# A change to a kernel

A Trainium2 kernel in raw Bass for eight cores. Each change is traced through the code before it is run; then its result is given, and at the end why.

## The inputs

From the reference program:

~~~python
kernel_name = 'mk_seq_preln_d1_jaxref_1024_c8040d'
def setup_inputs(seed: int = 0):
    np.random.seed(seed)
    _w = jnp.asarray
    def _L0_attn_setup():
        import jax, jax.numpy as jnp
        import numpy as np
        HEAD = 8
        BLOCK = 64
        D_MODEL = 1024
        key = jax.random.key(seed)
        ks = jax.random.split(key, 9)
        d = D_MODEL
        s = 0.02
        return {'src': jax.random.normal(ks[0], (4, 4096, d), dtype=jnp.float32), 'Wq': jax.random.normal(ks[1], (d, d), dtype=jnp.float32) * s, 'bq': jax.random.normal(ks[2], (d,), dtype=jnp.float32) * s, 'Wk': jax.random.normal(ks[3], (d, d), dtype=jnp.float32) * s, 'bk': jax.random.normal(ks[4], (d,), dtype=jnp.float32) * s, 'Wv': jax.random.normal(ks[5], (d, d), dtype=jnp.float32) * s, 'bv': jax.random.normal(ks[6], (d,), dtype=jnp.float32) * s, 'Wo': jax.random.normal(ks[7], (d, d), dtype=jnp.float32) * s, 'bo': jax.random.normal(ks[8], (d,), dtype=jnp.float32) * s}
    _L0_attn_in = _L0_attn_setup()
    def _L0_ffn_setup():
        import jax, jax.numpy as jnp
        import numpy as np
        import math
        BETA = 0.9
        THRESHOLD = 1.0
        NUM_STEPS = 5
        ALPHA = 2.0
        @jax.custom_vjp
        def spike_fn(u):
            return (u > 0).astype(u.dtype)
        def _spike_fwd(u):
            return (spike_fn(u), u)
        def _spike_bwd(u, g):
            s = jnp.pi / 2.0 * ALPHA * u
            return (g * (ALPHA / 2.0) / (1.0 + s * s),)
        spike_fn.defvjp(_spike_fwd, _spike_bwd)
        key = jax.random.key(seed)
        k1, k2, k3 = jax.random.split(key, 3)
        n_embd = 1024
        x = jax.random.normal(k1, (4, 2048, n_embd), dtype=jnp.float32)
        W_fc = jax.random.normal(k2, (4 * n_embd, n_embd), dtype=jnp.float32) / math.sqrt(n_embd)
        W_proj = jax.random.normal(k3, (n_embd, 4 * n_embd), dtype=jnp.float32) / math.sqrt(4 * n_embd)
        return {'x': x, 'W_fc': W_fc, 'W_proj': W_proj}
    _L0_ffn_in = _L0_ffn_setup()
    _d = {
        "L0_attn_src": _L0_attn_in["src"],
        "L0_attn_Wq": _L0_attn_in["Wq"],
        "L0_attn_bq": _L0_attn_in["bq"],
        "L0_attn_Wk": _L0_attn_in["Wk"],
        "L0_attn_bk": _L0_attn_in["bk"],
        "L0_attn_Wv": _L0_attn_in["Wv"],
        "L0_attn_bv": _L0_attn_in["bv"],
        "L0_attn_Wo": _L0_attn_in["Wo"],
        "L0_attn_bo": _L0_attn_in["bo"],
        "L0_ffn_W_fc": _L0_ffn_in["W_fc"],
        "L0_ffn_W_proj": _L0_ffn_in["W_proj"],
    }
    _x0 = _d["L0_attn_src"]
    _d["L0_attn_src"] = jax.random.normal(jax.random.fold_in(jax.random.key(seed), 1), (8, 2048, 1024), dtype=_x0.dtype)
    del _x0
    return _d
~~~

## The kernel

This version passes the check below.

~~~python
from contextlib import ExitStack
import numpy as np
import concourse.bass as bass
import concourse.mybir as mybir
from concourse.bass_utils import run_bass_kernel_spmd
F32 = mybir.dt.float32
BF16 = mybir.dt.bfloat16
ALU = mybir.AluOpType
AX = mybir.AxisListType
ACT = mybir.ActivationFunctionType
T = 2048
D = 1024
F = 4096
DKS = float(128 ** (-0.5))
EPS = 1e-5
BETA = 0.9
THRESHOLD = 1.0
NUM_STEPS = 5
def spikes(y):
    f = np.float32
    mem, total = f(0.0), 0
    for _ in range(NUM_STEPS):
        reset = f(THRESHOLD) if mem - f(THRESHOLD) > 0 else f(0.0)
        mem = f(f(f(BETA) * mem) + y) - reset
        total += bool(mem - f(THRESHOLD) > 0)
    return total
def spike_levels():
    levels = []
    for k in range(1, NUM_STEPS + 1):
        lo, hi = np.float32(0.0), np.float32(4.0)
        while np.nextafter(lo, hi) < hi:
            mid = np.float32((np.float64(lo) + np.float64(hi)) / 2)
            if spikes(mid) >= k:
                hi = mid
            else:
                lo = mid
        levels.append(float(lo))
    return levels
def qkv_keys(p):
    keys = []
    for h in range(8):
        keys += [("q", p, h), ("k", p, h)]
    return keys + [("v", p, tt, half) for half in range(2) for tt in range(4)]
EARLY_UP = 21
def block_keys(b):
    return qkv_keys(b + 1) if b < 3 else [("up", 0, fc) for fc in range(EARLY_UP)]
def main_order():
    keys = []
    for b in range(-1, 4):
        keys += block_keys(b)
        if b >= 0:
            keys += [("o", b, tt, half) for tt in range(4) for half in range(2)]
    keys += [("up", 0, fc) for fc in range(EARLY_UP, 32)]
    for t in range(1, 4):
        keys += [("up", t, fc) for fc in range(32)]
    return {k: n for n, k in enumerate(keys)}
def ln_unit(b, s, first):
    if b <= 2 and s >= first and (s - first) % 4 == 0 and (s - first) // 4 < 4:
        return 4 * (b + 2) + (s - first) // 4
    return None
LN_STATS, LN_RSTD, LN_SCALE, LN_TURN = 2, 3, 4, 6
def turn_order():
    keys = [("x", i) for i in range(4)]
    for b in range(-1, 4):
        for s in range(len(block_keys(b))):
            if (i := ln_unit(b, s, LN_TURN)) is not None:
                keys.append(("x", i))
            if b >= 0 and s % 2 == 1 and 3 <= s <= 17:
                keys.append(("pt", b, (s - 3) // 2))
    keys += [("x", i) for i in range(20, 32)]
    return {k: n for n, k in enumerate(keys)}
def build_nc():
    nc = bass.Bass("TRN2", target_bir_lowering=False)
    x_h = nc.dram_tensor("x", [T, D], F32, kind="ExternalInput").ap()
    wq_h = nc.dram_tensor("Wq", [8, 128, 1024], F32, kind="ExternalInput").ap()
    wk_h = nc.dram_tensor("Wk", [8, 128, 1024], F32, kind="ExternalInput").ap()
    wv_h = nc.dram_tensor("Wv", [2, 128, 4096], F32, kind="ExternalInput").ap()
    wo_h = nc.dram_tensor("Wo", [128, 8192], F32, kind="ExternalInput").ap()
    bias_h = nc.dram_tensor("bqkv", [128, 24], F32, kind="ExternalInput").ap()
    bo_h = nc.dram_tensor("bo", [D], F32, kind="ExternalInput").ap()
    w1_h = nc.dram_tensor("Wfc", [8, 128, 4096], F32, kind="ExternalInput").ap()
    w2_h = nc.dram_tensor("Wpr", [8, 128, 4096], F32, kind="ExternalInput").ap()
    out_h = nc.dram_tensor("out", [T, D], F32, kind="ExternalOutput").ap()
    x2_h = nc.dram_tensor("x2", [T, D], F32, kind="Internal").ap()
    ctx = ExitStack()
    e = ctx.enter_context
    base = (nc.sbuf_base + 63) // 64 * 64
    def at(name, offset, cols, dtype):
        return nc.alloc_sbuf_tensor_at(name, [128, cols], dtype, offset=base + offset)
    W1A, WQ, WK, WV, WO = 0, 49152, 65536, 81920, 98304
    WORK = 114688
    wq_sb = at("wq_sb", WQ, 8192, BF16)
    wk_sb = at("wk_sb", WK, 8192, BF16)
    wv_sb = at("wv_sb", WV, 8192, BF16)
    wo_sb = at("wo_sb", WO, 8192, BF16)
    xnt = [at(f"xnt_{i}", WORK + 8192 * i, 4096, BF16) for i in range(2)]
    q_sb = at("q_sb", WORK + 16384, 4096, BF16)
    k_sb = at("k_sb", WORK + 24576, 4096, BF16)
    V_AT, ATTN_AT = WORK + 32768, WORK + 40960
    v_sb = at("v_sb", V_AT, 4096, BF16)
    attn_sb = at("attn_sb", ATTN_AT, 4096, BF16)
    p_sb = [at(f"p_sb_{i}", WORK + 57344 + 512 * i, 256, BF16) for i in range(8)]
    bo_sb = at("bo_sb", WORK + 61440, 1024, F32)
    h_sb = [at(f"h_sb_{i}", WORK + 1024 * i, 512, BF16) for i in range(32)]
    xn2t = [at("xn2t_0", WORK + 49152, 4096, BF16), at("xn2t_1", WORK + 57344, 4096, BF16)]
    w1_at = [W1A + 8192 * i for i in range(6)] + [WQ, WQ + 8192]
    w2_at = [WK, WK + 8192, WV, WV + 8192, V_AT, ATTN_AT, WO, WO + 8192]
    w1_sb = [at(f"w1_sb_{i}", a, 4096, BF16) for i, a in enumerate(w1_at)]
    w2_sb = [at(f"w2_sb_{i}", a, 4096, BF16) for i, a in enumerate(w2_at)]
    xl = [at(f"xl_{i}", WORK + 65536 + 4096 * i, 1024, F32) for i in range(2)]
    xr = [at(f"xr_{i}", WORK + 73728 + 4096 * i, 1024, F32) for i in range(4)]
    xn = [at(f"xn_{i}", WORK + 90112 + 2048 * i, 1024, BF16) for i in range(2)]
    e_sb = [at(f"e_sb_{i}", WORK + 94208 + 1024 * i, 256, F32) for i in range(2)]
    pt_sb = [at(f"pt_sb_{i}", WORK + 96256 + 512 * i, 256, BF16) for i in range(2)]
    acc_sb = at("acc_sb", WORK + 94208, 1024, BF16)
    SMALL = WORK + 97280
    ident = at("ident", SMALL, 128, BF16)
    bias_sb = at("bias_sb", SMALL + 256, 24, F32)
    bqs_sb = at("bqs_sb", SMALL + 352, 8, F32)
    eps_sb = at("eps_sb", SMALL + 384, 1, F32)
    stat = [at(f"stat_{i}", SMALL + 416 + 64 * i, 12, F32) for i in range(2)]
    mv = [at(f"mv_{i}", SMALL + 544 + 32 * i, 2, F32) for i in range(2)]
    lnv = [at(f"lnv_{i}", SMALL + 608 + 32 * i, 1, F32) for i in range(2)]
    rstd = [at(f"rstd_{i}", SMALL + 672 + 32 * i, 1, F32) for i in range(2)]
    nmax = at("nmax", SMALL + 736, 4, F32)
    ssum = at("ssum", SMALL + 768, 4, F32)
    rsum = at("rsum", SMALL + 800, 4, F32)
    ps_m = [e(nc.psum_tensor(f"ps_m{i}", [128, 512], F32)) for i in range(3)]
    ps_t = e(nc.psum_tensor("ps_t", [128, 1024], BF16))
    ps_y = [e(nc.psum_tensor(f"ps_y{i}", [128, 1024], F32)) for i in range(2)]
    ps_s = [ps_y[0][:, 0:512], ps_y[0][:, 512:1024]]
    ps_v = ps_y[1]
    def sem(name):
        return e(nc.semaphore(name))
    ld_xr = [sem(f"ld_xr{i}") for i in range(4)]
    ld_xl = [sem(f"ld_xl{i}") for i in range(2)]
    ld_bias, ld_bo, ld_wo = sem("ld_bias"), sem("ld_bo"), sem("ld_wo")
    ld_wq = [sem(f"ld_wq{i}") for i in range(8)]
    ld_wk = [sem(f"ld_wk{i}") for i in range(8)]
    ld_wv = [sem(f"ld_wv{i}") for i in range(2)]
    ld_w1 = [sem(f"ld_w1{i}") for i in range(8)]
    ld_w2 = [sem(f"ld_w2{i}") for i in range(8)]
    st_x2 = [sem(f"st_x2{i}") for i in range(4)]
    st_out = [sem(f"st_out{i}") for i in range(4)]
    st_last = sem("st_last")
    full_m = [sem(f"full_m{i}") for i in range(3)]
    free_m = [sem(f"free_m{i}") for i in range(3)]
    full_t, free_t = sem("full_t"), sem("free_t")
    full_s, free_s = sem("full_s"), sem("free_s")
    full_v, free_v = sem("full_v"), sem("free_v")
    full_y, free_y = sem("full_y"), sem("free_y")
    ac_ln, ac_rstd, ac_exp = sem("ac_ln"), sem("ac_rstd"), sem("ac_exp")
    ve_var, ve_xn, ve_p, ve_sq = sem("ve_var"), sem("ve_xn"), sem("ve_p"), sem("ve_sq")
    ve_bqs, ve_eps, ve_out = sem("ve_bqs"), sem("ve_eps"), sem("ve_out")
    ve_c = sem("ve_c")
    gp_id = sem("gp_id")
    main_no = main_order()
    turn_no = turn_order()
    levels = spike_levels()
    def bank(key):
        return ps_m[main_no[key] % 3]
    def filled(key):
        return full_m[main_no[key] % 3], main_no[key] // 3 + 1
    def emptied(key):
        return free_m[main_no[key] % 3], main_no[key] // 3 + 1
    def ln_source(i):
        if i < 4:
            return xr[i], (ld_xr[i], 16)
        return xl[i % 2], (ld_xl[i % 2], 16 * ((i - 4) // 2 + 1))
    def ln_target(i):
        return xnt[i // 4 % 2] if i < 16 else xn2t[i // 4 % 2]
    def tensor_program(E):
        def turn_free(key):
            if turn_no[key] > 0:
                E.wait_ge(free_t, turn_no[key])
        def turn_x(i):
            E.wait_ge(ve_xn, i + 1)
            if i == 0:
                E.wait_ge(gp_id, 2)
            turn_free(("x", i))
            for c in range(8):
                m = E.transpose(ps_t[:, c * 128:(c + 1) * 128],
                                xn[i % 2][:, c * 128:(c + 1) * 128], ident[:])
            m.then_inc(full_t, 1)
        def main_free(key):
            if main_no[key] >= 3:
                E.wait_ge(free_m[main_no[key] % 3], main_no[key] // 3)
        def q_or_k(key):
            kind, p, h = key
            w_sb, loaded = (wq_sb, ld_wq) if kind == "q" else (wk_sb, ld_wk)
            if h == 0 and kind == "q":
                E.wait_ge(free_t, turn_no[("x", 4 * p + 3)] + 1)
            if p == 0:
                E.wait_ge(loaded[h], 16)
            main_free(key)
            for c in range(8):
                k0 = h * 1024 + c * 128
                m = E.matmul(bank(key)[:], w_sb[:, k0:k0 + 128],
                             xnt[p % 2][:, c * 512:(c + 1) * 512],
                             start=(c == 0), stop=(c == 7))
            m.then_inc(filled(key)[0], 1)
        def v_group(key):
            _, p, tt, half = key
            if p == 0:
                E.wait_ge(ld_wv[half], 16)
            main_free(key)
            for c in range(8):
                k0 = half * 4096 + c * 512
                m = E.matmul(bank(key)[:],
                             xnt[p % 2][:, c * 512 + tt * 128:c * 512 + (tt + 1) * 128],
                             wv_sb[:, k0:k0 + 512], start=(c == 0), stop=(c == 7))
            m.then_inc(filled(key)[0], 1)
        def o_group(key):
            _, p, tt, half = key
            if tt == 0 and half == 0:
                E.wait_ge(free_v, 8 * p + 8)
                if p == 0:
                    E.wait_ge(ld_wo, 16)
            main_free(key)
            for h in range(8):
                k0 = h * 1024 + half * 512
                m = E.matmul(bank(key)[:], attn_sb[:, h * 512 + tt * 128:h * 512 + (tt + 1) * 128],
                             wo_sb[:, k0:k0 + 512], start=(h == 0), stop=(h == 7))
            m.then_inc(filled(key)[0], 1)
        def up_group(key):
            _, t, fc = key
            if fc == 0:
                E.wait_ge(free_t, turn_no[("x", 16 + 4 * t + 3)] + 1)
            if t == 0 and fc % 4 == 0:
                E.wait_ge(ld_w1[fc // 4], 16)
            main_free(key)
            for c in range(8):
                k0 = (fc % 4) * 1024 + c * 128
                m = E.matmul(bank(key)[:], w1_sb[fc // 4][:, k0:k0 + 128],
                             xn2t[t % 2][:, c * 512:(c + 1) * 512],
                             start=(c == 0), stop=(c == 7))
            m.then_inc(filled(key)[0], 1)
        def main(key):
            if key[0] in "qk":
                q_or_k(key)
            elif key[0] == "v":
                v_group(key)
            elif key[0] == "o":
                o_group(key)
            else:
                up_group(key)
        def scores(p, h):
            n = 8 * p + h
            E.wait_ge(*emptied(("q", p, h)))
            E.wait_ge(*emptied(("k", p, h)))
            if n >= 2:
                E.wait_ge(free_s, n - 1)
            for bl in range(8):
                m = E.matmul(
                    ps_s[n % 2][(bl // 4) * 64:(bl // 4) * 64 + 64,
                                (bl % 4) * 64:(bl % 4) * 64 + 64],
                    q_sb[:, h * 512 + bl * 64:h * 512 + (bl + 1) * 64],
                    k_sb[:, h * 512 + bl * 64:h * 512 + (bl + 1) * 64],
                    start=True, stop=True)
            m.then_inc(full_s, 1)
        def turn_p(p, h):
            E.wait_ge(ve_p, 8 * p + h + 1)
            turn_free(("pt", p, h))
            for i in range(2):
                m = E.transpose(ps_t[:, i * 128:(i + 1) * 128],
                                p_sb[h][:, i * 128:(i + 1) * 128], ident[:])
            m.then_inc(full_t, 1)
        def values(p, h):
            n = 8 * p + h
            E.wait_ge(free_t, turn_no[("pt", p, h)] + 1)
            if h % 4 == 0:
                E.wait_ge(*emptied(("v", p, 3, h // 4)))
            if n > 0:
                E.wait_ge(free_v, n)
            for bl in range(8):
                kb = (bl % 2) * 64
                p0 = (bl % 4) // 2 * 128 + (bl // 4) * 64
                o0 = (bl % 2) * 512 + (bl // 2) * 64
                v0 = (bl // 2) * 1024 + h * 128
                m = E.matmul(ps_v[:, o0:o0 + 64], v_sb[kb:kb + 64, v0:v0 + 128],
                             pt_sb[h % 2][kb:kb + 64, p0:p0 + 64], start=True, stop=True)
            m.then_inc(full_v, 1)
        def y_free(t, tt):
            n = 4 * t + tt
            if n == 0:
                E.wait_ge(free_s, 32)
            elif n == 1:
                E.wait_ge(free_v, 32)
            else:
                E.wait_ge(free_y, n - 1)
        def down_step(t, tt, fc, half):
            if tt == 0 and half == 0:
                E.wait_ge(ve_sq, 32 * t + fc + 1)
                if t == 0 and fc % 4 == 0:
                    E.wait_ge(ld_w2[fc // 4], 16)
            k0 = (fc % 4) * 1024 + half * 512
            return E.matmul(ps_y[tt % 2][:, half * 512:(half + 1) * 512],
                            h_sb[fc][:, tt * 128:(tt + 1) * 128],
                            w2_sb[fc // 4][:, k0:k0 + 512], start=(fc == 0), stop=(fc == 31))
        for i in range(4):
            turn_x(i)
        for b in range(-1, 4):
            for s, key in enumerate(block_keys(b)):
                if (i := ln_unit(b, s, LN_TURN)) is not None:
                    turn_x(i)
                if b >= 0 and s % 2 == 0 and s < 16:
                    scores(b, s // 2)
                if b >= 0 and s % 2 == 1 and 3 <= s <= 17:
                    turn_p(b, (s - 3) // 2)
                if b >= 0 and s % 2 == 1 and 5 <= s <= 19:
                    values(b, (s - 5) // 2)
                main(key)
            if b >= 0:
                for tt in range(4):
                    for half in range(2):
                        main(("o", b, tt, half))
        for fc in range(EARLY_UP, 32):
            main(("up", 0, fc))
        for t in range(4):
            if t > 0:
                for fc in range(32):
                    main(("up", t, fc))
            for tt in range(4):
                y_free(t, tt)
                if t == 3 and tt == 3:
                    for half in range(2):
                        for fc in range(32):
                            m = down_step(t, tt, fc, half)
                        m.then_inc(full_y, 1)
                    continue
                for fc in range(32):
                    if t < 3 and tt in (1, 2) and fc % 16 == 0:
                        turn_x(16 + 4 * (t + 1) + 2 * (tt - 1) + fc // 16)
                    for half in range(2):
                        m = down_step(t, tt, fc, half)
                m.then_inc(full_y, 1)
    def scalar_program(E):
        def ln_rstd(i):
            E.wait_ge(ve_var, i + 1)
            if i == 0:
                E.wait_ge(ve_eps, 1)
            E.activation(lnv[i % 2][:], mv[i % 2][:, 1:2], ACT.Ln,
                         bias=eps_sb[:, 0:1]).then_inc(ac_ln, 1)
            E.wait_ge(ac_ln, i + 1)
            E.activation(rstd[i % 2][:], lnv[i % 2][:], ACT.Exp, scale=-0.5).then_inc(ac_rstd, 1)
        def turn_copy(i):
            E.wait_ge(full_t, turn_no[("x", i)] + 1)
            dst = ln_target(i)[:].rearrange("p (c t) -> p c t", c=8)
            E.copy(dst[:, :, (i % 4) * 128:(i % 4 + 1) * 128],
                   ps_t[:].rearrange("p (c t) -> p c t", c=8)).then_inc(free_t, 1)
        def main(key):
            E.wait_ge(*filled(key))
            if key[0] == "q":
                h = key[2]
                if key == ("q", 0, 0):
                    E.wait_ge(ve_bqs, 1)
                    E.wait_ge(ld_bias, 16)
                m = E.activation(q_sb[:, h * 512:(h + 1) * 512], bank(key)[:], ACT.Identity,
                                 bias=bqs_sb[:, h:h + 1], scale=DKS)
            elif key[0] == "k":
                h = key[2]
                m = E.activation(k_sb[:, h * 512:(h + 1) * 512], bank(key)[:], ACT.Identity,
                                 bias=bias_sb[:, 8 + h:9 + h])
            else:
                m = E.activation(h_sb[key[2]][:], bank(key)[:], ACT.Relu)
            m.then_inc(emptied(key)[0], 1)
        def exps(p, h):
            n = 8 * p + h
            E.wait_ge(free_s, n + 1)
            E.activation(e_sb[n % 2][:], e_sb[n % 2][:], ACT.Exp).then_inc(ac_exp, 1)
        def store_x2(p, tt):
            for half in range(2):
                E.wait_ge(*emptied(("o", p, tt, half)))
            j = 4 * p + tt
            E.dma_start(out=x2_h[j * 128:(j + 1) * 128, :], in_=xr[tt][:]).then_inc(st_x2[tt], 16)
        def value_copy(p, h):
            E.wait_ge(full_v, 8 * p + h + 1)
            src = bass.AP(ps_v[:].tensor, 0, [[1024, 128], [512, 2], [64, 4], [1, 64]])
            dst = bass.AP(attn_sb[:].tensor, h * 512, [[4096, 128], [64, 2], [128, 4], [1, 64]])
            E.activation(dst, src, ACT.Identity,
                         bias=bias_sb[:, 16 + h:17 + h]).then_inc(free_v, 1)
        E.dma_start(out=bias_sb[:], in_=bias_h).then_inc(ld_bias, 16)
        ln_rstd(0)
        ln_rstd(1)
        turn_copy(0)
        ln_rstd(2)
        turn_copy(1)
        ln_rstd(3)
        turn_copy(2)
        turn_copy(3)
        for b in range(-1, 4):
            for s, key in enumerate(block_keys(b)):
                if (i := ln_unit(b, s, LN_TURN)) is not None:
                    turn_copy(i)
                if b >= 0 and s % 2 == 1 and 5 <= s <= 19:
                    value_copy(b, (s - 5) // 2)
                if key[0] != "v":
                    main(key)
                if b >= 0 and s % 2 == 0 and s < 16:
                    exps(b, s // 2)
                if (i := ln_unit(b, s, LN_RSTD)) is not None:
                    ln_rstd(i)
            if b >= 0:
                for tt in range(4):
                    store_x2(b, tt)
        for fc in range(EARLY_UP, 32):
            main(("up", 0, fc))
        for t in range(4):
            if t > 0:
                for fc in range(32):
                    main(("up", t, fc))
            if t < 3:
                i = 20 + 4 * t
                ln_rstd(i)
                ln_rstd(i + 1)
                turn_copy(i)
                ln_rstd(i + 2)
                turn_copy(i + 1)
                ln_rstd(i + 3)
                turn_copy(i + 2)
                turn_copy(i + 3)
    def vector_program(E):
        steps = 0
        def chained(instruction):
            nonlocal steps
            steps += 1
            instruction.then_inc(ve_c, 1)
            return steps
        def ln_stats(i):
            src, loaded = ln_source(i)
            E.wait_ge(*loaded)
            chained(E.bn_stats(stat[i % 2][:, 0:6], src[:, 0:512]))
            n = chained(E.bn_stats(stat[i % 2][:, 6:12], src[:, 512:1024]))
            E.wait_ge(ve_c, n)
            E.bn_aggr(mv[i % 2][:], stat[i % 2][:]).then_inc(ve_var, 1)
        def ln_scale(i):
            src, _ = ln_source(i)
            E.wait_ge(ac_rstd, i + 1)
            if i >= 2:
                E.wait_ge(full_t, turn_no[("x", i - 2)] + 1)
            E.tensor_scalar(xn[i % 2][:], src[:], mv[i % 2][:, 0:1], rstd[i % 2][:, 0:1],
                            ALU.subtract, ALU.mult).then_inc(ve_xn, 1)
        def softmax_shift(p, h):
            n = 8 * p + h
            s4 = ps_s[n % 2][:, 0:256].rearrange("p (g k) -> p g k", g=4)
            E.wait_ge(full_s, n + 1)
            c = chained(E.tensor_reduce(nmax[:], s4, AX.X, ALU.max, negate=True))
            E.wait_ge(ve_c, c)
            E.tensor_tensor(e_sb[n % 2][:].rearrange("p (g k) -> p g k", g=4), s4,
                            nmax[:].unsqueeze(2).broadcast_to([128, 4, 64]),
                            ALU.add).then_inc(free_s, 1)
        def softmax_scale(p, h):
            n = 8 * p + h
            e4 = e_sb[n % 2][:].rearrange("p (g k) -> p g k", g=4)
            E.wait_ge(ac_exp, n + 1)
            c = chained(E.tensor_reduce(ssum[:], e4, AX.X, ALU.add))
            E.wait_ge(ve_c, c)
            c = chained(E.reciprocal(rsum[:], ssum[:]))
            E.wait_ge(ve_c, c)
            E.tensor_tensor(p_sb[h][:].rearrange("p (g k) -> p g k", g=4), e4,
                            rsum[:].unsqueeze(2).broadcast_to([128, 4, 64]),
                            ALU.mult).then_inc(ve_p, 1)
        def p_copy(p, h):
            E.wait_ge(full_t, turn_no[("pt", p, h)] + 1)
            E.tensor_copy(pt_sb[h % 2][:], ps_t[:, 0:256]).then_inc(free_t, 1)
        def v_copy(key):
            _, p, tt, half = key
            E.wait_ge(*filled(key))
            v0 = tt * 1024 + half * 512
            E.tensor_copy(v_sb[:, v0:v0 + 512], bank(key)[:]).then_inc(emptied(key)[0], 1)
        def add_bo(p, tt):
            E.wait_ge(ld_xr[tt], 16 * (p + 1))
            if p == 0 and tt == 0:
                E.wait_ge(ld_bo, 16)
            return chained(E.tensor_tensor(xr[tt][:], xr[tt][:], bo_sb[:], ALU.add))
        def o_add(p, tt, added):
            E.wait_ge(ve_c, added)
            for half in range(2):
                key = ("o", p, tt, half)
                hs = slice(half * 512, (half + 1) * 512)
                E.wait_ge(*filled(key))
                E.tensor_tensor(xr[tt][:, hs], bank(key)[:], xr[tt][:, hs],
                                ALU.add).then_inc(emptied(key)[0], 1)
        def square(t, fc):
            E.wait_ge(*emptied(("up", t, fc)))
            E.tensor_tensor(h_sb[fc][:], h_sb[fc][:], h_sb[fc][:], ALU.mult).then_inc(ve_sq, 1)
        def spike_count(y, acc, x, before, last):
            if before > 0:
                E.wait_ge(ve_out, before)
            c = chained(E.tensor_single_scalar(acc, y, levels[0], ALU.is_gt))
            for level in levels[1:]:
                E.wait_ge(ve_c, c)
                m = E.scalar_tensor_tensor(acc, y, level, acc, ALU.is_gt, ALU.add)
                if level != levels[-1]:
                    c = chained(m)
            m.then_inc(free_y, 1)
            E.wait_ge(free_y, last)
            E.scalar_tensor_tensor(x, acc, 1.0 / NUM_STEPS, x, ALU.mult,
                                   ALU.add).then_inc(ve_out, 1)
        def outputs(t, tt):
            n = 4 * t + tt
            E.wait_ge(full_y, n + 1)
            E.wait_ge(ld_xr[tt], 16 * (5 + t))
            spike_count(ps_y[tt % 2][:], acc_sb[:], xr[tt][:], n, n + 1)
        E.memset(eps_sb[:], EPS).then_inc(ve_eps, 1)
        ln_stats(0)
        ln_stats(1)
        ln_scale(0)
        ln_stats(2)
        ln_scale(1)
        ln_stats(3)
        ln_scale(2)
        E.wait_ge(ld_bias, 16)
        E.tensor_single_scalar(bqs_sb[:], bias_sb[:, 0:8], DKS, ALU.mult).then_inc(ve_bqs, 1)
        ln_scale(3)
        for b in range(-1, 4):
            keys = block_keys(b)
            added = {}
            for s, key in enumerate(keys):
                if b >= 0 and s % 2 == 0 and s < 16:
                    softmax_shift(b, s // 2)
                if b >= 0 and s % 2 == 1 and 3 <= s <= 17:
                    p_copy(b, (s - 3) // 2)
                if b >= 0 and s % 2 == 1 and s < 16:
                    softmax_scale(b, s // 2)
                if (i := ln_unit(b, s, LN_SCALE)) is not None:
                    ln_scale(i)
                if (i := ln_unit(b, s, LN_STATS)) is not None:
                    ln_stats(i)
                if key[0] == "v":
                    v_copy(key)
                if b == 3 and s > 0:
                    square(0, s - 1)
                if b >= 0 and s >= len(keys) - 4:
                    tt = s - (len(keys) - 4)
                    added[tt] = add_bo(b, tt)
            if b == 3:
                square(0, EARLY_UP - 1)
            if b >= 0:
                for tt in range(4):
                    o_add(b, tt, added[tt])
        for fc in range(EARLY_UP, 32):
            square(0, fc)
        for t in range(4):
            if t > 0:
                outputs(t - 1, 3)
                for fc in range(32):
                    square(t, fc)
            if t < 3:
                i = 20 + 4 * t
                ln_stats(i)
                ln_stats(i + 1)
                ln_scale(i)
                ln_scale(i + 1)
                ln_stats(i + 2)
                outputs(t, 0)
                ln_scale(i + 2)
                ln_stats(i + 3)
                ln_scale(i + 3)
            else:
                outputs(t, 0)
            outputs(t, 1)
            outputs(t, 2)
        E.wait_ge(ld_xr[3], 16 * 8)
        for half in range(2):
            hs = slice(half * 512, (half + 1) * 512)
            E.wait_ge(full_y, 16 + half)
            spike_count(ps_y[1][:, hs], acc_sb[:, hs], xr[3][:, hs], 15, 16 + half)
    def gpsimd_program(E):
        def w_load(dst, src, done):
            E.dma_start(out=dst, in_=src).then_inc(done, 16)
        def store_out(t, tt):
            j = 4 * t + tt
            E.wait_ge(ve_out, j + 1)
            E.dma_start(out=out_h[j * 128:(j + 1) * 128, :], in_=xr[tt][:]).then_inc(st_out[tt], 16)
        def w1_load(i):
            w_load(w1_sb[i][:], w1_h[i], ld_w1[i])
        def w2_load(i):
            w_load(w2_sb[i][:], w2_h[i], ld_w2[i])
        E.iota(ident[:], [[1, 128]], base=0, channel_multiplier=-1,
               allow_small_or_imprecise_dtypes=True).then_inc(gp_id, 1)
        E.wait_ge(gp_id, 1)
        E.tensor_single_scalar(ident[:], ident[:], 0.0, ALU.is_equal).then_inc(gp_id, 1)
        E.wait_ge(ld_xr[1], 16)
        for h in range(8):
            hs = slice(h * 1024, (h + 1) * 1024)
            w_load(wq_sb[:, hs], wq_h[h], ld_wq[h])
            w_load(wk_sb[:, hs], wk_h[h], ld_wk[h])
        for half in range(2):
            w_load(wv_sb[:, half * 4096:(half + 1) * 4096], wv_h[half], ld_wv[half])
        E.wait_ge(*filled(("v", 0, 0, 0)))
        w_load(wo_sb[:], wo_h, ld_wo)
        for i in range(6):
            E.wait_ge(*filled(("v", i // 2 + 1, 0, 0) if i % 2 else ("q", i // 2 + 1, 4)))
            w1_load(i)
        E.wait_ge(*filled(("q", 3, 7)))
        w1_load(6)
        w1_load(7)
        E.wait_ge(*filled(("k", 3, 7)))
        w2_load(0)
        w2_load(1)
        E.wait_ge(*filled(("v", 3, 3, 1)))
        w2_load(2)
        w2_load(3)
        E.wait_ge(full_v, 32)
        w2_load(4)
        E.wait_ge(*filled(("o", 3, 3, 1)))
        w2_load(5)
        w2_load(6)
        w2_load(7)
        for t in range(3):
            for tt in range(4):
                store_out(t, tt)
    def sync_program(E):
        def rows(src, j):
            return src[j * 128:(j + 1) * 128, :]
        def xl_load(i):
            src = rows(x_h, i) if i < 16 else rows(x2_h, i - 16)
            if i >= 6:
                E.wait_ge(ve_xn, i - 1)
            if i >= 16:
                E.wait_ge(st_x2[i % 4], 16 * ((i - 16) // 4 + 1))
            E.dma_start(out=xl[i % 2][:], in_=src).then_inc(ld_xl[i % 2], 16)
        def xr_load(k, tt):
            src = rows(x_h, 4 * k + tt) if k < 4 else rows(x2_h, 4 * (k - 4) + tt)
            if 0 < k < 5:
                E.wait_ge(st_x2[tt], 16 * k)
            elif k > 4:
                E.wait_ge(st_out[tt], 16 * (k - 4))
            E.dma_start(out=xr[tt][:], in_=src).then_inc(ld_xr[tt], 16)
        for tt in range(4):
            xr_load(0, tt)
        E.wait_ge(ld_wk[0], 16)
        for i in range(4, 8):
            xl_load(i)
        E.dma_start(out=bo_sb[:], in_=bass.AP(bo_h.tensor, 0, [[0, 128], [1, 1024]])).then_inc(ld_bo, 16)
        xl_load(8)
        xl_load(9)
        for b in range(3):
            for i in (4 * b + 10, 4 * b + 11):
                xl_load(i)
            if b > 0:
                for tt in range(4):
                    xr_load(b, tt)
            for i in (4 * b + 12, 4 * b + 13):
                xl_load(i)
        for tt in range(4):
            xr_load(3, tt)
        for t in range(4):
            if 0 < t < 3:
                for i in (4 * t + 20, 4 * t + 21):
                    xl_load(i)
            for tt in range(4):
                xr_load(4 + t, tt)
            if t < 3:
                for i in (4 * t + 22, 4 * t + 23):
                    xl_load(i)
        for tt in range(3):
            E.wait_ge(ve_out, 13 + tt)
            E.dma_start(out=rows(out_h, 12 + tt), in_=xr[tt][:]).then_inc(st_last, 16)
        for half in range(2):
            hs = slice(half * 512, (half + 1) * 512)
            E.wait_ge(ve_out, 16 + half)
            E.dma_start(out=rows(out_h, 15)[:, hs], in_=xr[3][:, hs]).then_inc(st_last, 16)
        for tt in range(4):
            E.wait_ge(st_out[tt], 16 * 3)
        E.wait_ge(st_last, 16 * 5)
    with nc.Block() as block:
        @block.tensor
        def _(E):
            tensor_program(E)
        @block.vector
        def _(E):
            vector_program(E)
        @block.scalar
        def _(E):
            scalar_program(E)
        @block.gpsimd
        def _(E):
            gpsimd_program(E)
        @block.sync
        def _(E):
            sync_program(E)
    ctx.close()
    return nc
_NC_CACHE = None
def get_nc():
    global _NC_CACHE
    if _NC_CACHE is None:
        _NC_CACHE = build_nc()
    return _NC_CACHE
def kernel(L0_attn_src, L0_attn_Wq, L0_attn_bq, L0_attn_Wk, L0_attn_bk,
           L0_attn_Wv, L0_attn_bv, L0_attn_Wo, L0_attn_bo,
           L0_ffn_W_fc, L0_ffn_W_proj):
    nc = get_nc()
    def f32(a):
        return np.asarray(a, dtype=np.float32)
    def whole(a):
        return np.ascontiguousarray(a)
    x = f32(L0_attn_src)
    def by_head(w):
        return whole(f32(w).reshape(8, 128, 8, 128).transpose(2, 1, 0, 3).reshape(8, 128, 1024))
    wv = f32(L0_attn_Wv).reshape(8, 128, 2, 512).transpose(2, 1, 0, 3).reshape(2, 128, 4096)
    wo = f32(L0_attn_Wo).reshape(8, 128, 1024).transpose(1, 0, 2).reshape(128, 8192)
    bias = np.stack([f32(b).reshape(8, 128) for b in (L0_attn_bq, L0_attn_bk, L0_attn_bv)])
    w1 = f32(L0_ffn_W_fc).reshape(8, 4, 128, 8, 128).transpose(0, 4, 1, 3, 2).reshape(8, 128, 4096)
    w2 = f32(L0_ffn_W_proj).reshape(1024, 8, 4, 128).transpose(1, 3, 2, 0).reshape(8, 128, 4096)
    common = {
        "Wq": by_head(L0_attn_Wq),
        "Wk": by_head(L0_attn_Wk),
        "Wv": whole(wv),
        "Wo": whole(wo),
        "bqkv": whole(bias.transpose(2, 0, 1).reshape(128, 24)),
        "bo": whole(f32(L0_attn_bo)),
        "Wfc": whole(w1),
        "Wpr": whole(w2),
    }
    in_maps = [dict(common, x=whole(x[c])) for c in range(8)]
    res = run_bass_kernel_spmd(nc, in_maps, core_ids=list(range(8)))
    return np.stack([res.results[c]["out"] for c in range(8)], axis=0)
~~~

## The check

Each version is built for the chip and then run in the instruction-level simulator with its race detector on. The run must end, and the outputs must be finite and agree with the reference within bounds. A version can fail by a data race, a semaphore race, a deadlock, NaN or inf, wrong values, a read of memory that it has not written, or a refusal by the build. The simulator fills memory that was never written with NaN and refuses most reads of bytes that still belong to an earlier tile.

## Change 1, to the kernel above

~~~diff
--- before.py
+++ after.py
@@ -58,6 +58,7 @@
     if b <= 2 and s >= first and (s - first) % 4 == 0 and (s - first) // 4 < 4:
         return 4 * (b + 2) + (s - first) // 4
     return None
+LAST = [(2, 0, 512), (2, 512, 512), (3, 0, 512), (3, 512, 256), (3, 768, 256)]
 LN_STATS, LN_RSTD, LN_SCALE, LN_TURN = 2, 3, 4, 6
 def turn_order():
     keys = [("x", i) for i in range(4)]
@@ -163,6 +164,9 @@
         return full_m[main_no[key] % 3], main_no[key] // 3 + 1
     def emptied(key):
         return free_m[main_no[key] % 3], main_no[key] // 3 + 1
+    def last_bank(piece):
+        tt, first, n = piece
+        return ps_m[0][:, 0:n] if piece == LAST[-1] else ps_y[tt % 2][:, first:first + n]
     def ln_source(i):
         if i < 4:
             return xr[i], (ld_xr[i], 16)
@@ -288,15 +292,15 @@
                 E.wait_ge(free_v, 32)
             else:
                 E.wait_ge(free_y, n - 1)
-        def down_step(t, tt, fc, half):
-            if tt == 0 and half == 0:
+        def down_step(out, t, tt, fc, first, n):
+            if tt == 0 and first == 0:
                 E.wait_ge(ve_sq, 32 * t + fc + 1)
                 if t == 0 and fc % 4 == 0:
                     E.wait_ge(ld_w2[fc // 4], 16)
-            k0 = (fc % 4) * 1024 + half * 512
-            return E.matmul(ps_y[tt % 2][:, half * 512:(half + 1) * 512],
+            k0 = (fc % 4) * 1024 + first
+            return E.matmul(out,
                             h_sb[fc][:, tt * 128:(tt + 1) * 128],
-                            w2_sb[fc // 4][:, k0:k0 + 512], start=(fc == 0), stop=(fc == 31))
+                            w2_sb[fc // 4][:, k0:k0 + n], start=(fc == 0), stop=(fc == 31))
         for i in range(4):
             turn_x(i)
         for b in range(-1, 4):
@@ -322,17 +326,20 @@
                     main(("up", t, fc))
             for tt in range(4):
                 y_free(t, tt)
-                if t == 3 and tt == 3:
-                    for half in range(2):
+                if t == 3 and tt >= 2:
+                    for piece in (piece for piece in LAST if piece[0] == tt):
+                        if piece == LAST[-1]:
+                            E.wait_ge(free_m[0], sum(n % 3 == 0 for n in main_no.values()))
                         for fc in range(32):
-                            m = down_step(t, tt, fc, half)
+                            m = down_step(last_bank(piece), t, tt, fc, *piece[1:])
                         m.then_inc(full_y, 1)
                     continue
                 for fc in range(32):
                     if t < 3 and tt in (1, 2) and fc % 16 == 0:
                         turn_x(16 + 4 * (t + 1) + 2 * (tt - 1) + fc // 16)
                     for half in range(2):
-                        m = down_step(t, tt, fc, half)
+                        m = down_step(ps_y[tt % 2][:, half * 512:(half + 1) * 512],
+                                      t, tt, fc, half * 512, 512)
                 m.then_inc(full_y, 1)
     def scalar_program(E):
         def ln_rstd(i):
@@ -560,12 +567,14 @@
             else:
                 outputs(t, 0)
             outputs(t, 1)
-            outputs(t, 2)
-        E.wait_ge(ld_xr[3], 16 * 8)
-        for half in range(2):
-            hs = slice(half * 512, (half + 1) * 512)
-            E.wait_ge(full_y, 16 + half)
-            spike_count(ps_y[1][:, hs], acc_sb[:, hs], xr[3][:, hs], 15, 16 + half)
+            if t < 3:
+                outputs(t, 2)
+        for n, (tt, first, cols) in enumerate(LAST):
+            cs = slice(first, first + cols)
+            E.wait_ge(full_y, 15 + n)
+            E.wait_ge(ld_xr[tt], 16 * 8)
+            spike_count(last_bank((tt, first, cols)), acc_sb[:, cs], xr[tt][:, cs],
+                        max(14, 13 + n if n < 4 else 16), 15 + n)
     def gpsimd_program(E):
         def w_load(dst, src, done):
             E.dma_start(out=dst, in_=src).then_inc(done, 16)
@@ -655,16 +664,16 @@
             if t < 3:
                 for i in (4 * t + 22, 4 * t + 23):
                     xl_load(i)
-        for tt in range(3):
+        for tt in range(2):
             E.wait_ge(ve_out, 13 + tt)
             E.dma_start(out=rows(out_h, 12 + tt), in_=xr[tt][:]).then_inc(st_last, 16)
-        for half in range(2):
-            hs = slice(half * 512, (half + 1) * 512)
-            E.wait_ge(ve_out, 16 + half)
-            E.dma_start(out=rows(out_h, 15)[:, hs], in_=xr[3][:, hs]).then_inc(st_last, 16)
+        for n, (tt, first, cols) in enumerate(LAST):
+            cs = slice(first, first + cols)
+            E.wait_ge(ve_out, 15 + n)
+            E.dma_start(out=rows(out_h, 12 + tt)[:, cs], in_=xr[tt][:, cs]).then_inc(st_last, 16)
         for tt in range(4):
             E.wait_ge(st_out[tt], 16 * 3)
-        E.wait_ge(st_last, 16 * 5)
+        E.wait_ge(st_last, 16 * 7)
     with nc.Block() as block:
         @block.tensor
         def _(E):
~~~

### Trace

1. The hunks in diff order.
 - `LAST`: five pieces (tt, first column, width), namely (2,0,512), (2,512,512), (3,0,512), (3,512,256), (3,768,256).
 - `last_bank`: the last piece maps to `ps_m[0][:, 0:256]`, the others to a slice of `ps_y[tt % 2]`.
 - `down_step`: now takes the output, the first column and the width.
 - Tensor tail: t=3, tt=2 and 3 run piece by piece, with a wait on `free_m[0]` before the last piece and one `full_y` increment each.
 - Ordinary tensor loop: passes the old slices explicitly.
 - Vector tail: `outputs(3, 2)` goes; five `spike_count` calls over slices of `acc_sb` and `xr`.
 - Sync tail: two whole-row stores, five piece stores, final `st_last` wait at 16 * 7.

2. Do the pieces tile the outputs? For tt=2, 0..511 and 512..1023. For tt=3, 0..511, 512..767 and 768..1023. The weight start is `k0 = (fc % 4) * 1024 + first`: for fc=0 and the last piece 768..1023, for fc=17 1024+768..2047, for fc=31 3072+768=3840..4095 in `w2_sb[7]`. The left operand `h_sb[fc][:, tt * 128:...]` is unchanged. Every contraction covers fc 0..31 with start at 0 and stop at 31. In the ordinary loop, `half * 512, 512` reproduces the former k0 and output, and `first == 0` is the former `half == 0`. Values agree.

3. Do the guards within `down_step` still run where needed? The waits on `ve_sq` and `ld_w2` occur at tt=0 only. For t=3, tt=0 goes through the ordinary loop and waits `ve_sq` up to 96+32=128 before tt=2 or 3. All `h_sb` and `w2_sb` data is therefore ready on the same in-order Tensor queue.

4. PSUM banks. `ps_m` takes three banks, `ps_t` one, each `ps_y` two, giving eight. The pieces use: `ps_y[0]` first bank, `ps_y[0]` second, `ps_y[1]` first, `ps_y[1]` second (columns 512..767), and `ps_m[0]`. Five different banks. Could Tensor write a bank that Vector is reading? While Vector counts piece n, Tensor writes piece n+1 or later, always elsewhere. Had the two 256-column pieces shared `ps_y[1]`'s second bank, the second would collide with the read of the first, since the Trainium skill's PSUM page treats two engines on one bank and quadrant as a collision whatever the columns. The move to `ps_m[0]` removes that pair.

5. Entry to those banks. `y_free(3, 2)` has n=14 and waits `free_y >= 13`; Vector's increments 1..14 come from outputs 0..13 in order, so 13 means output 12, the former user of `ps_y[0]`, has been read. `y_free(3, 3)` waits 14, meaning output 13, the former user of `ps_y[1]`. Neither needs a piece to be freed, so nothing circular arises.

6. Is the `free_m[0]` target right? Keys: blocks -1..2 give 4*24=96, block 3 gives 21 ups, the o groups 4*8=32, remaining first ups 11, later ups 96. Total 256, numbered 0..255. Multiples of three: 0, 3, ..., 255, which is 86. Number 255 is ("up", 3, 31), so the last up group uses `ps_m[0]` and is the 86th user. Each key has one increment: q, k and up from the Scalar `main`, v from `v_copy`, o from `o_add`. The semaphore therefore ends at exactly 86, and reaching it means the Relu of up 255 has finished reading. Different engines increment it, but the full total admits no alternative set of increments. Scalar's Relu depends on `full_m[0]` reaching 86, already issued by Tensor. No later writer or reader of `ps_m[0]` exists other than Vector's final piece. The write is ordered and the wait is satisfiable.

7. Accumulation flags. Each piece has its own start at fc=0 and all 32 steps finish before the next piece begins. By the PSUM page a starting matmul clears bits of its whole bank; with five separate banks and no open group there, no partial sum is disturbed.

8. `full_y` counts. Outputs 0..13 give 14. Pieces give 15, 16, 17, 18, 19; Vector waits `15 + n` for n=0..4. The increment is on matmul fc=31, and the TensorE page says matmuls complete in program order. At 15 all of piece 0 is in PSUM; at 19 the `ps_m[0]` piece is.

9. Reuse of `acc_sb`. `max(14, 13 + n if n < 4 else 16)` gives 14, 14, 15, 16, 16. Piece 0 overwrites columns 0..511, last read by output 13, at `ve_out` 14. Piece 1 overwrites 512..1023, last read by the same instruction, 14. Piece 2 overwrites 0..511, read by piece 0, at 15. Piece 3 overwrites 512..767, read by piece 1, at 16. Piece 4 overwrites 768..1023, also read by piece 1, at 16. Is 14 too low for piece 1 because piece 0 may still be in flight? Its columns are disjoint from piece 0's. Each value covers the true last reader.

10. Chain within a piece. The first compare and the middle steps increment `ve_c`, each next one waits on its own count; the last step increments `free_y`. `last` is 15+n: after outputs' 14, piece 0's increment makes 15, piece 4's 19. The final add is thus behind the completed accumulator. Operands: one PSUM tensor (y) at most, `acc` bf16 and `x` fp32 in SBUF, same kinds as before at smaller widths. Tuple equality makes `last_bank((tt, first, cols))` select `ps_m[0]` for Vector too.

11. Residual rows. The removed `outputs(3, 2)` carried `ld_xr[2] >= 128`; the new loop waits `ld_xr[tt], 16 * 8` for tt=2 and 3. Loads k=0..7 give eight increments, so 128 is reached and denotes the k=7 data.

12. Stores. `ve_out` is 13 and 14 for outputs 12 and 13, then 15..19 for the pieces; sync waits 13, 14, then 15+n. The stores read only the completed columns and write disjoint DRAM regions: `rows(out_h, 14)` in two, `rows(out_h, 15)` in three. While a store of piece 2 runs, Vector writes columns 512 and up of `xr[3]`, disjoint. Stores number 2+5=7, matching 112 at the end; only the full total is waited for. GpSimd stores `ve_out` 1..12 only.

13. Forecast: no fault found. The riskiest new access is the last piece's write to `ps_m[0]`, after Scalar's Relu of up 255; `E.wait_ge(free_m[0], sum(n % 3 == 0 for n in main_no.values()))` with value 86 closes it. The version should pass.

Verdict before the run: it passes the check (chance of passing: 96 in 100).

### Result

The version passed the check. It also gave the right result on a Trainium2 chip.

## Why change 1 passed

A near version failed with a data race:

~~~text
PsumBankConflict: PSUM bank conflict (core 0): DVE READ(ps_y1) and the earlier PE WRITE(ps_y1) both use PSUM bank 7, partitions 0-31, and nothing orders them: the earlier instruction is PE instruction #3933 and engine DVE is only synchronized with PE instructions through #3904.
Prior Instruction I-4818 :  PE Matmult out=[dt.float32@ps_y1_set+768:[[1024, 128], [1, 256]]] in=[dt.bfloat16@w2_sb_7_111_set+768:[[4096, 128], [1, 256]], dt.bfloat16@h_sb_28_90_set+384:[[512, 128], [1, 128]]] start_tensor_calc=False stop_tensor_calc=False tile_size=(128, 128) tile_position=(0, 0) 
[cut]
~~~

From that version to this one (the hunks that bear on the fault; 2 others are left out):

~~~diff
--- before.py
+++ after.py
@@ -165,4 +165,7 @@
     def emptied(key):
         return free_m[main_no[key] % 3], main_no[key] // 3 + 1
+    def last_bank(piece):
+        tt, first, n = piece
+        return ps_m[0][:, 0:n] if piece == LAST[-1] else ps_y[tt % 2][:, first:first + n]
     def ln_source(i):
         if i < 4:
@@ -296,5 +299,5 @@
                     E.wait_ge(ld_w2[fc // 4], 16)
             k0 = (fc % 4) * 1024 + first
-            return E.matmul(ps_y[tt % 2][:, first:first + n],
+            return E.matmul(out,
                             h_sb[fc][:, tt * 128:(tt + 1) * 128],
                             w2_sb[fc // 4][:, k0:k0 + n], start=(fc == 0), stop=(fc == 31))
@@ -325,7 +328,9 @@
                 y_free(t, tt)
                 if t == 3 and tt >= 2:
-                    for _, first, n in (piece for piece in LAST if piece[0] == tt):
+                    for piece in (piece for piece in LAST if piece[0] == tt):
+                        if piece == LAST[-1]:
+                            E.wait_ge(free_m[0], sum(n % 3 == 0 for n in main_no.values()))
                         for fc in range(32):
-                            m = down_step(t, tt, fc, first, n)
+                            m = down_step(last_bank(piece), t, tt, fc, *piece[1:])
                         m.then_inc(full_y, 1)
                     continue
@@ -568,5 +574,5 @@
             E.wait_ge(full_y, 15 + n)
             E.wait_ge(ld_xr[tt], 16 * 8)
-            spike_count(ps_y[tt % 2][:, cs], acc_sb[:, cs], xr[tt][:, cs],
+            spike_count(last_bank((tt, first, cols)), acc_sb[:, cs], xr[tt][:, cs],
                         max(14, 13 + n if n < 4 else 16), 15 + n)
     def gpsimd_program(E):
~~~

The weak point is the split of row block 3's second half into (3, 512, 256) and (3, 768, 256). Vector reads one piece while Tensor fills the next. With `ps_y[tt % 2][:, first:first + n]`, both pieces lie in bank 7.

The near version's message shows the clash. Its write goes to `ps_y1` +768 from `h_sb_28`, so it is fc=28 of the last piece. Vector is synchronized through PE #3904, and 3933 - 3904 = 29, so #3904 is fc=31 of the piece before. That is exactly what `E.wait_ge(full_y, 15 + n)` with n=3 gives.

The rule, from the message and the Trainium skill's PSUM page, is that two engines may not use one bank and quadrant unordered, even at disjoint columns. `last_bank` puts the last piece in `ps_m[0]`, so the five pieces use five banks.

The borrowed bank is safe because `E.wait_ge(free_m[0], sum(n % 3 == 0 for n in main_no.values()))` waits for 86. That is the Relu of ("up", 3, 31), key 255 and the bank's last earlier reader. A version without that wait was not run.

The trace in hindsight. The forecast was right. Step 4 decided it: it named the clash of the two 256-column pieces in the second bank of `ps_y[1]` and the move that removes it, and the near version's message confirms this. Step 6 closed the new risk; 96 + 21 + 32 + 11 + 96 = 256 keys and 86 multiples of three both recount. The `ve_out` thresholds 14, 14, 15, 16, 16 and the final 7 * 16 = 112 recount too. The simulator pass and the right result on the chip settle the values and the ending of the run. No step rested on left-out lines.

To carry over. When a tail of matmul output is cut into pieces that another engine drains while the next is written, compare the pieces by PSUM bank, not by column. If a bank is borrowed to separate them, check that the writer waits for the release of that bank's last earlier user.
